# A change to a kernel

A Trainium2 kernel in raw Bass. Each change is traced through the code before it is run; then its result is given, and at the end why.

## The reference

~~~python
import numpy as np
import jax
import jax.numpy as jnp
def _softmax(x, axis=-1):
    return jax.nn.softmax(x, axis=axis)
def _gelu(x):
    return jax.nn.gelu(x, approximate=True)
def _silu(x):
    return jax.nn.silu(x)
def _sigmoid(x):
    return jax.nn.sigmoid(x)
def _layernorm(x, axis=-1, eps=1e-05):
    m = jnp.mean(x, axis=axis, keepdims=True)
    v = jnp.var(x, axis=axis, keepdims=True)
    return (x - m) / jnp.sqrt(v + eps)
def _scatter_add(tgt, idx, src, axis=0):
    return tgt.at[idx].add(src)
def _segment_sum(src, seg, n):
    return jax.ops.segment_sum(src, seg, n)
kernel_name = 'mk_rec_standalone_d1_rec_r8_cd14e1'
def setup_inputs(seed: int=0):
    np.random.seed(seed)
    _w = jnp.asarray
    def _rec_inputs():
        import jax
        import jax.numpy as jnp
        _rk = jax.random.key(seed)
        r_F = -7.10856e-05 + 0.999911 * jax.random.normal(jax.random.fold_in(_rk, 1), (2048, 64, 128), jnp.float32)
        return r_F
    r_F = _rec_inputs()
    def _L0_rec_setup():
        import jax, jax.numpy as jnp
        import numpy as np
        B, NF, D = (1024, 64, 128)
        key = jax.random.key(seed)
        k1, k2, k3, k4 = jax.random.split(key, 4)
        F = jax.random.normal(k1, (B, NF, D), dtype=jnp.float32)
        W = jax.random.normal(k2, (NF, NF, D), dtype=jnp.float32) * 0.05
        K_w = jax.random.normal(k3, (D, D), dtype=jnp.float32) * (1.0 / np.sqrt(D))
        Q_w = jax.random.normal(k4, (D, D), dtype=jnp.float32) * (1.0 / np.sqrt(D))
        return {'F': F, 'W': W, 'K_w': K_w, 'Q_w': Q_w}
    _L0_rec_all = _L0_rec_setup()
    _L0_rec_in = {k: v for k, v in _L0_rec_all.items() if k in ('W', 'K_w', 'Q_w')}
    del _L0_rec_all
    return {'r_F': r_F, 'L0_rec_W': _L0_rec_in['W'], 'L0_rec_K_w': _L0_rec_in['K_w'], 'L0_rec_Q_w': _L0_rec_in['Q_w']}
def reference(r_F, L0_rec_W, L0_rec_K_w, L0_rec_Q_w):
    import jax
    import jax.numpy as jnp
    def _L0_rec_ref(F, W, K_w, Q_w):
        import jax, jax.numpy as jnp
        import numpy as np
        B, NF, D = (1024, 64, 128)
        Kf = jnp.einsum('bjd,ed->bje', F, K_w)
        S = jnp.einsum('bid,bjd->bij', F, Kf)
        out = jnp.einsum('bij,ijd->bid', S, W)
        out = out + jnp.einsum('bid,ed->bie', F, Q_w)
        return out
    y = _L0_rec_ref(r_F, L0_rec_W, L0_rec_K_w, L0_rec_Q_w)
    return y
_drawn_inputs = setup_inputs
def setup_inputs(seed=0):
    import zlib
    import numpy as np
    out = dict(_drawn_inputs(seed))
    spreads = {}
    factors = {}
    for name, (base, spread) in spreads.items():
        noise = np.random.default_rng([zlib.crc32(name.encode()), seed]).standard_normal(out[name].shape)
        drawn = base * np.exp(spread * noise) if base else spread * noise
        out[name] = jnp.asarray(drawn.astype(out[name].dtype))
    for name, factor in factors.items():
        out[name] = (out[name] * factor).astype(out[name].dtype)
    return out
~~~

## The kernel

This version passes the check below.

~~~python
from contextlib import ExitStack
import concourse.bass as bass
from concourse import mybir
F32 = mybir.dt.float32
F32R = mybir.dt.float32r
ALU = mybir.AluOpType
COPY = mybir.ActivationFunctionType.Copy
P = 128
D = 128
N = 64
B = 2048
TILES = B // P
UNITS = 8
UB = P // UNITS
TOK = UB * N
KP = UB // 2
HALF = N // 2
IR = HALF // UNITS
BANK = 512
CK = BANK // (2 * N)
CHUNKS = UNITS * TOK // BANK
FIRST = 4
PIECES = FIRST * TOK // BANK
PAIRS = UNITS // 2
RING = 6
SPLIT = 3
OBUF = 5
WARM = 8
FILL = {2: 50}
FILL.update((t, 108) for t in range(3, TILES))
BOTH = [v for v in range(FIRST, TILES * UNITS) if v in (4, 5) or v >= UNITS and v % UNITS in (0, 4, 6)]
def build(nc, f_0, f_t, k_t, q_t, w, out):
    with ExitStack() as ctx:
        def sbuf(name, shape, dt=F32):
            return ctx.enter_context(nc.sbuf_tensor(name, shape, dt))
        def psum(name, shape):
            return ctx.enter_context(nc.psum_tensor(name, shape, F32))
        def sem(name):
            return ctx.enter_context(nc.semaphore(name))
        f_ring = sbuf("f_ring", [D, RING, 2, KP, 2, N])
        f_hi = sbuf("f_hi", [D, SPLIT, TOK], F32R)
        f_lo = sbuf("f_lo", [D, SPLIT, TOK], F32R)
        kf = sbuf("kf", [D, UNITS, KP, 2, N])
        s_t = sbuf("s_t", [P, HALF, P])
        w_sb = sbuf("w_sb", [P, HALF, D])
        q_out = sbuf("q_out", [D, 2, N, P])
        o_sb = sbuf("o_sb", [D, OBUF, 2, IR * P])
        k_raw, q_raw = s_t[:, 0, :], s_t[:, 1, :]
        k_hi = sbuf("k_hi", [D, D], F32R)
        k_lo = sbuf("k_lo", [D, D], F32R)
        q_hi = sbuf("q_hi", [D, D], F32R)
        q_lo = sbuf("q_lo", [D, D], F32R)
        zeros = f_hi[:, 2, 0:BANK]
        ps = psum("ps", [P, 8, BANK])
        f_half = [sem(f"f_half{n}") for n in range(4)]
        f_first = [sem(f"f_first{n}") for n in range(PIECES)]
        f_in = [sem(f"f_in{n}") for n in range(RING)]
        k_in, q_in, w_in = sem("k_in"), sem("q_in"), sem("w_in")
        o_stored = [sem(f"o_stored{n}") for n in range(OBUF)]
        zeros_done = sem("zeros_done")
        khi_done, klo_done = sem("khi_done"), sem("klo_done")
        qhi_done, qlo_done = sem("qhi_done"), sem("qlo_done")
        fhi_first, fhi_dve, flo_first = sem("fhi_first"), sem("fhi_dve"), sem("flo_first")
        fhi_done, flo_done = sem("fhi_done"), sem("flo_done")
        k_done, kf_copied = sem("k_done"), sem("kf_copied")
        q_done, q_copied = sem("q_done"), sem("q_copied")
        s_done, s_copied, s_copied_act = sem("s_done"), sem("s_copied"), sem("s_copied_act")
        o_done, out_done, out_half = sem("o_done"), sem("out_done"), sem("out_half")
        def wait(eng, semaphore, count):
            if count > 0:
                eng.wait_ge(semaphore, count)
        def f_cols(c):
            return f_ring[:, c // 4, c // 2 % 2, c % 2 * CK:(c % 2 + 1) * CK, :, :].rearrange("d k h i -> d (k h i)")
        def f_half_cols(h):
            return f_ring[:, 0, 0, h * (CK // 2):(h + 1) * (CK // 2), :, :].rearrange("d k h i -> d (k h i)")
        def half_cols(h):
            return slice(h * (BANK // 2), (h + 1) * (BANK // 2))
        def piece_cols(c):
            return slice(c % 2 * BANK, (c % 2 + 1) * BANK)
        def f_unit(v):
            return f_ring[:, v // 2 % RING, v % 2, :, :, :].rearrange("d k h i -> d (k h i)")
        def f_loads(v):
            return v // 2 // RING + (1 if v // 2 % RING >= 2 else 0)
        def scores_of(p):
            return ps[:, 2 * p:2 * p + 2, :].rearrange("p e (k s m) -> p s m (e k)", k=KP, s=2)
        def same_cols(p):
            return slice(2 * p * KP, 2 * (p + 1) * KP)
        def cross_cols(p):
            return slice(N + 2 * p * KP, N + 2 * (p + 1) * KP)
        def scores_of_unit(e):
            return ps[:, e, :].rearrange("p (k s m) -> p s m k", k=KP, s=2)
        def same_unit(e):
            return slice(e * KP, (e + 1) * KP)
        def cross_unit(e):
            return slice(N + e * KP, N + (e + 1) * KP)
        lower, upper = slice(0, N), slice(N, P)
        block = ctx.enter_context(nc.Block())
        @block.sync
        def _(sp):
            def load_half(h):
                sp.dma_start(f_half_cols(h), f_0[h // 2, :, half_cols(h % 2)]).then_inc(f_half[h], 16)
            def load_first(c):
                sp.dma_start(f_cols(c), f_0[c, :, :]).then_inc(f_first[c], 16)
            def load_f(p):
                sp.dma_start(f_ring[:, p % RING, :, :, :, :].rearrange("d u k h i -> d (u k h i)"),
                             f_t[p, :, :]).then_inc(f_in[p % RING], 16)
            def store(t, k):
                n = t * UNITS + k
                sp.wait_ge(out_done, n + 1)
                sp.dma_start(out[t, k, :, :],
                             o_sb[:, n % OBUF, :, :].rearrange("d s n -> d (s n)")).then_inc(o_stored[n % OBUF], 16)
            load_half(0)
            load_half(2)
            load_half(3)
            for c in range(2, PIECES):
                load_first(c)
            for p in range(2, RING):
                load_f(p)
            sp.dma_start(w_sb[:, :, :].rearrange("j m d -> j (m d)"), w).then_inc(w_in, 16)
            for t in range(TILES):
                if t >= 1:
                    for k in range(4, UNITS):
                        store(t - 1, k)
                if t < TILES - 1:
                    for k in range(4):
                        store(t, k)
            t = TILES - 1
            slot = t * UNITS % OBUF
            sp.wait_ge(out_half, 1)
            sp.dma_start(out[t, 0, :, 0:IR * P], o_sb[:, slot, 0, :]).then_inc(o_stored[slot], 16)
            sp.wait_ge(out_done, t * UNITS + 1)
            sp.dma_start(out[t, 0, :, IR * P:2 * IR * P], o_sb[:, slot, 1, :]).then_inc(o_stored[slot], 16)
            for k in range(1, UNITS):
                store(t, k)
            for n in range(OBUF):
                uses = len(range(n, TILES * UNITS, OBUF)) + (1 if n == slot else 0)
                sp.wait_ge(o_stored[n], 16 * uses)
        @block.scalar
        def _(act):
            def split_half(h):
                act.wait_ge(f_half[h], 16)
                nc.scalar.activation(f_hi[:, 0, half_cols(h)], f_half_cols(h), COPY).then_inc(fhi_first, 1)
            def split_first(c):
                act.wait_ge(f_first[c], 16)
                wait(act, q_done, 2 * (c // 2 - SPLIT) + 2)
                nc.scalar.activation(f_hi[:, c // 2 % SPLIT, piece_cols(c)], f_cols(c), COPY).then_inc(fhi_first, 1)
            def split_f(v):
                if v >= TILES * UNITS:
                    return
                act.wait_ge(f_in[v // 2 % RING], 16 * f_loads(v))
                act.wait_ge(q_done, 2 * (v - SPLIT) + 2)
                nc.scalar.activation(f_hi[:, v % SPLIT, :], f_unit(v), COPY).then_inc(fhi_done, 1)
            def copy_kf(t, c):
                act.wait_ge(k_done, t * CHUNKS + c + 1)
                nc.scalar.activation(kf[:, c // 2, c % 2 * CK:(c % 2 + 1) * CK, :, :].rearrange("d k h i -> d (k h i)"),
                                     ps[:, 2 * c % 8, :], COPY).then_inc(kf_copied, 1)
            def copy_q(t, c):
                act.wait_ge(q_done, t * CHUNKS + c + 1)
                if c == 0:
                    wait(act, out_done, (t - 1) * UNITS)
                at = c * CK
                nc.scalar.activation(
                    q_out[:, t % 2, :, :].rearrange("d i (h b) -> d i h b", h=2)[:, :, :, at:at + CK],
                    ps[:, (2 * c + 1) % 8, :].rearrange("d (k h i) -> d i h k", k=CK, h=2),
                    COPY).then_inc(q_copied, 1)
            def copy_s(t, p):
                act.wait_ge(s_done, t * UNITS + 2 * p + 2)
                src, same, cross = scores_of(p), same_cols(p), cross_cols(p)
                nc.scalar.activation(s_t[:, :, same], src[:, 0, :, :], COPY)
                nc.scalar.activation(s_t[upper, :, cross], src[lower, 1, :, :], COPY)
                nc.scalar.activation(s_t[lower, :, cross], src[upper, 1, :, :], COPY).then_inc(s_copied_act, 1)
            def load_next(t, j):
                p = t * PAIRS + j + RING
                if p < TILES * PAIRS:
                    act.wait_ge(s_done, t * UNITS + 2 * j + 2)
                    act.dma_start(f_ring[:, p % RING, :, :, :, :].rearrange("d u k h i -> d (u k h i)"),
                                  f_t[p, :, :]).then_inc(f_in[p % RING], 16)
            act.dma_start(k_raw, k_t).then_inc(k_in, 16)
            act.dma_start(f_half_cols(1), f_0[0, :, half_cols(1)]).then_inc(f_half[1], 16)
            act.dma_start(q_raw, q_t).then_inc(q_in, 16)
            act.wait_ge(k_in, 16)
            nc.scalar.activation(k_hi[:, :], k_raw, COPY).then_inc(khi_done, 1)
            split_half(0)
            split_half(1)
            act.wait_ge(q_in, 16)
            nc.scalar.activation(q_hi[:, :], q_raw, COPY).then_inc(qhi_done, 1)
            split_half(2)
            split_half(3)
            copy_kf(0, 0)
            copy_q(0, 0)
            split_first(3)
            copy_kf(0, 1)
            copy_q(0, 1)
            copy_kf(0, 2)
            split_first(5)
            copy_q(0, 2)
            copy_kf(0, 3)
            copy_q(0, 3)
            split_first(7)
            for c in range(4, CHUNKS):
                copy_kf(0, c)
                copy_q(0, c)
                if c == 7:
                    split_f(6)
                if c == 9:
                    split_f(7)
                if c == 13:
                    split_f(9)
            split_f(10)
            for t in range(1, TILES):
                copy_s(t - 1, 1)
                copy_s(t - 1, 3)
                load_next(t - 1, 0)
                for c in range(CHUNKS):
                    copy_kf(t, c)
                    copy_q(t, c)
                    if c in (3, 7, 11):
                        load_next(t - 1, c // 4 + 1)
                    if c % 4 == 1:
                        split_f(t * UNITS + 3 + c // 2)
                split_f((t + 1) * UNITS + 2)
            t, e = TILES - 1, UNITS - 1
            copy_s(t, 1)
            copy_s(t, 2)
            act.wait_ge(s_done, t * UNITS + e + 1)
            src, same, cross = scores_of_unit(e), same_unit(e), cross_unit(e)
            nc.scalar.activation(s_t[:, :, same], src[:, 0, :, :], COPY)
            nc.scalar.activation(s_t[upper, :, cross], src[lower, 1, :, :], COPY)
            nc.scalar.activation(s_t[lower, :, cross], src[upper, 1, :, :], COPY).then_inc(s_copied_act, 1)
        @block.vector
        def _(dve):
            def low_half(h):
                dve.wait_ge(fhi_first, h + 1)
                nc.vector.tensor_tensor(f_lo[:, 0, half_cols(h)], f_half_cols(h), f_hi[:, 0, half_cols(h)].bitcast(F32),
                                        ALU.subtract).then_inc(flo_first, 1)
            def low_piece(c):
                slot, cols = c // 2 % SPLIT, piece_cols(c)
                nc.vector.tensor_tensor(f_lo[:, slot, cols], f_cols(c), f_hi[:, slot, cols].bitcast(F32),
                                        ALU.subtract).then_inc(flo_first, 1)
            def low_first(c):
                dve.wait_ge(fhi_first, (c + 7) // 2)
                low_piece(c)
            def both_first(c):
                dve.wait_ge(f_first[c], 16)
                wait(dve, q_done, 2 * (c // 2 - SPLIT) + 2)
                if c == 4:
                    dve.wait_ge(k_done, 1)
                nc.vector.tensor_copy(f_hi[:, c // 2 % SPLIT, piece_cols(c)], f_cols(c)).then_inc(fhi_dve, 1)
                dve.wait_ge(fhi_dve, c // 2)
                low_piece(c)
            def low_unit(v):
                nc.vector.tensor_tensor(f_lo[:, v % SPLIT, :], f_unit(v), f_hi[:, v % SPLIT, :].bitcast(F32),
                                        ALU.subtract).then_inc(flo_done, 1)
            def low_f(v):
                if v >= TILES * UNITS:
                    return
                dve.wait_ge(fhi_done, sum(1 for x in range(FIRST, v + 1) if x not in BOTH))
                low_unit(v)
            def both_f(v):
                if v >= TILES * UNITS:
                    return
                dve.wait_ge(f_in[v // 2 % RING], 16 * f_loads(v))
                dve.wait_ge(q_done, 2 * (v - SPLIT) + 2)
                nc.vector.tensor_copy(f_hi[:, v % SPLIT, :], f_unit(v)).then_inc(fhi_dve, 1)
                dve.wait_ge(fhi_dve, 3 + sum(1 for x in BOTH if x <= v))
                low_unit(v)
            def copy_s(t, p):
                dve.wait_ge(s_done, t * UNITS + 2 * p + 2)
                src, same, cross = scores_of(p), same_cols(p), cross_cols(p)
                nc.vector.tensor_copy(s_t[:, :, same], src[:, 0, :, :])
                nc.vector.tensor_copy(s_t[upper, :, cross], src[lower, 1, :, :])
                nc.vector.tensor_copy(s_t[lower, :, cross], src[upper, 1, :, :]).then_inc(s_copied, 1)
            def sum_out(t, k):
                n = t * UNITS + k
                dve.wait_ge(o_done, n + 1)
                if k == 0:
                    dve.wait_ge(q_copied, (t + 1) * CHUNKS)
                again = 1 if n - OBUF == (TILES - 1) * UNITS else 0
                wait(dve, o_stored[n % OBUF], (n // OBUF + again) * 16)
                bank = 2 * k % 8
                nc.vector.tensor_tensor(
                    o_sb[:, n % OBUF, :, :], ps[:, bank:bank + 2, :],
                    q_out[:, t % 2, :, :].rearrange("d (s m) b -> d s (m b)", s=2)[:, :, k * IR * P:(k + 1) * IR * P],
                    ALU.add).then_inc(out_done, 1)
            def half_sum(k, half):
                t, bank = TILES - 1, 2 * k % 8
                n = t * UNITS + k
                return nc.vector.tensor_tensor(
                    o_sb[:, n % OBUF, half, :], ps[:, bank + half, :],
                    q_out[:, t % 2, half * HALF + k * IR:half * HALF + (k + 1) * IR, :].rearrange("d m b -> d (m b)"),
                    ALU.add)
            nc.vector.memset(zeros.bitcast(F32), 0.0).then_inc(zeros_done, 1)
            dve.wait_ge(khi_done, 1)
            nc.vector.tensor_tensor(k_lo[:, :], k_raw, k_hi[:, :].bitcast(F32),
                                    ALU.subtract).then_inc(klo_done, 1)
            low_half(0)
            low_half(1)
            dve.wait_ge(qhi_done, 1)
            nc.vector.tensor_tensor(q_lo[:, :], q_raw, q_hi[:, :].bitcast(F32),
                                    ALU.subtract).then_inc(qlo_done, 1)
            low_half(2)
            low_half(3)
            for c in range(2, PIECES, 2):
                both_first(c)
                low_first(c + 1)
            both_f(4)
            both_f(5)
            low_f(6)
            low_f(7)
            both_f(8)
            low_f(9)
            for t in range(TILES - 1):
                v = (t + 1) * UNITS
                copy_s(t, 0)
                low_f(v + 2)
                copy_s(t, 2)
                low_f(v + 3)
                both_f(v + 4)
                low_f(v + 5)
                both_f(v + 6)
                low_f(v + 7)
                both_f(v + 8)
                low_f(v + 9)
                for k in range(UNITS):
                    sum_out(t, k)
            t = TILES - 1
            copy_s(t, 0)
            e = UNITS - 2
            dve.wait_ge(s_done, t * UNITS + e + 1)
            src, same, cross = scores_of_unit(e), same_unit(e), cross_unit(e)
            nc.vector.tensor_copy(s_t[:, :, same], src[:, 0, :, :])
            nc.vector.tensor_copy(s_t[upper, :, cross], src[lower, 1, :, :])
            nc.vector.tensor_copy(s_t[lower, :, cross], src[upper, 1, :, :]).then_inc(s_copied, 1)
            n = t * UNITS
            dve.wait_ge(o_done, n + 1)
            dve.wait_ge(q_copied, TILES * CHUNKS)
            dve.wait_ge(o_stored[n % OBUF], n // OBUF * 16)
            half_sum(0, 0).then_inc(out_half, 1)
            half_sum(0, 1).then_inc(out_done, 1)
            for k in range(1, UNITS):
                sum_out(t, k)
        @block.tensor
        def _(pe):
            def three(dst, w_hi, w_lo, hi, lo):
                nc.tensor.matmul(dst, w_hi[:, :], hi, start=True, stop=False)
                nc.tensor.matmul(dst, w_hi[:, :], lo, start=False, stop=False)
                return nc.tensor.matmul(dst, w_lo[:, :], hi, start=False, stop=True)
            def k_product(c):
                three(ps[:, 2 * c % 8, :], k_hi, k_lo, f_hi[:, c // 2 % SPLIT, piece_cols(c)],
                      f_lo[:, c // 2 % SPLIT, piece_cols(c)]).then_inc(k_done, 1)
            def q_product(c):
                three(ps[:, (2 * c + 1) % 8, :], q_hi, q_lo, f_hi[:, c // 2 % SPLIT, piece_cols(c)],
                      f_lo[:, c // 2 % SPLIT, piece_cols(c)]).then_inc(q_done, 1)
            def k_halves(c):
                for h in range(2):
                    pe.wait_ge(flo_first, 2 * c + h + 1)
                    ins = three(ps[:, 2 * c, half_cols(h)], k_hi, k_lo, f_hi[:, 0, half_cols(2 * c + h)],
                                f_lo[:, 0, half_cols(2 * c + h)])
                ins.then_inc(k_done, 1)
            def project(t):
                for c in range(CHUNKS):
                    n = t * CHUNKS + c
                    if n < 2:
                        k_halves(n)
                        if n == 0:
                            pe.wait_ge(qlo_done, 1)
                        q_product(n)
                        continue
                    if n < PIECES:
                        pe.wait_ge(flo_first, n + 3)
                    elif n % 2 == 0:
                        pe.wait_ge(flo_done, n // 2 - FIRST + 1)
                    if c >= 4:
                        pe.wait_ge(kf_copied, n - 3)
                    elif t >= 1:
                        pe.wait_ge(s_copied_act if c % 2 else s_copied, (t - 1) * 2 + c // 2 + 1)
                    k_product(n)
                    if c >= 4:
                        pe.wait_ge(q_copied, n - 3)
                    q_product(n)
                    for x in range(FILL.get(t, 0) * c // CHUNKS, FILL.get(t, 0) * (c + 1) // CHUNKS):
                        pe.wait_ge(zeros_done, 1)
            def scores(t, e):
                v = t * UNITS + e
                for k in range(KP):
                    for h in range(2):
                        rows = f_ring[:, v // 2 % RING, v % 2, k, h, :].rearrange("d (s m) -> d s m", s=2)
                        if h:
                            rows = rows[:, ::-1, :]
                        ins = nc.tensor.matmul(ps[h * N:(h + 1) * N, e, k * N:(k + 1) * N],
                                               kf[:, e, k, h, :], rows, start=True, stop=True)
                ins.then_inc(s_done, 1)
            def scores_tile(t):
                for e in range(UNITS):
                    if t == 0:
                        pe.wait_ge(kf_copied, max(2 * e + 2, 13 + e // 2))
                        if e % 2:
                            pe.wait_ge(q_copied, 13 + e // 2)
                    elif e % 2 == 0:
                        pe.wait_ge(out_done, (t - 1) * UNITS + 5 + e // 2)
                    scores(t, e)
            def row_block(t, k):
                bank = 2 * k % 8
                for x in range(IR):
                    m = k * IR + x
                    for s in range(2):
                        half = slice(s * N, (s + 1) * N)
                        cols = s_t[half, m, :].rearrange("p (h b) -> p h b", h=2)
                        if s:
                            cols = cols[:, ::-1, :]
                        ins = nc.tensor.matmul(ps[:, bank + s, x * P:(x + 1) * P], w_sb[half, m, :], cols,
                                               start=True, stop=True)
                ins.then_inc(o_done, 1)
            def rows_tile(t):
                if t == 0:
                    pe.wait_ge(w_in, 16)
                if t == TILES - 1:
                    pe.wait_ge(s_copied, 2 * t + 2)
                    pe.wait_ge(s_copied_act, 2 * t + 3)
                for k in range(UNITS):
                    if k >= 4:
                        pe.wait_ge(out_done, t * UNITS + k - 3)
                    elif t < TILES - 1:
                        pe.wait_ge(kf_copied, (t + 1) * CHUNKS + 13 + k)
                        pe.wait_ge(q_copied, (t + 1) * CHUNKS + 13 + k)
                    row_block(t, k)
            pe.wait_ge(zeros_done, 1)
            for n in range(WARM):
                nc.tensor.matmul(ps[:, 0, :], zeros[:, 0:P], zeros, start=True, stop=True)
            pe.wait_ge(klo_done, 1)
            project(0)
            for t in range(TILES):
                scores_tile(t)
                if t < TILES - 1:
                    project(t + 1)
                rows_tile(t)
def kernel(r_F, L0_rec_W, L0_rec_K_w, L0_rec_Q_w):
    import numpy as np
    import concourse.bacc as bacc
    from concourse.bass_utils import run_bass_kernel_spmd
    f = np.asarray(r_F).reshape(B // (2 * UB), 2 * TOK, D)
    arrays = {
        "f_0": np.ascontiguousarray(f[:2].reshape(PIECES, BANK, D).transpose(0, 2, 1)),
        "f_t": np.ascontiguousarray(f.transpose(0, 2, 1)),
        "k_t": np.ascontiguousarray(np.asarray(L0_rec_K_w).T),
        "q_t": np.ascontiguousarray(np.asarray(L0_rec_Q_w).T),
        "w": np.ascontiguousarray(np.asarray(L0_rec_W).reshape(2, HALF, N, D).transpose(0, 2, 1, 3)).reshape(P, HALF * D),
    }
    nc = bacc.Bacc("TRN2", target_bir_lowering=False, num_devices=1, dynamic_dma_scratch_size=1024)
    args = [nc.dram_tensor(n, a.shape, F32, kind="ExternalInput").ap() for n, a in arrays.items()]
    out = nc.dram_tensor("out", (TILES, UNITS, D, 2 * IR * P), F32, kind="ExternalOutput").ap()
    build(nc, *args, out)
    r = run_bass_kernel_spmd(nc, [arrays], core_ids=[0])
    o = np.asarray(r.results[0]["out"]).reshape(TILES, UNITS, D, 2, IR, 2, N)
    return np.ascontiguousarray(o.transpose(0, 6, 5, 3, 1, 4, 2)).reshape(B, N, D)
~~~

## The check

Each version is built for the chip and then run in the instruction-level simulator with its race detector on. The run must end, and the outputs must be finite and agree with the reference within bounds. A version can fail by a data race, a semaphore race, a deadlock, NaN or inf, wrong values, a read of memory that it has not written, or a refusal by the build. The simulator fills memory that was never written with NaN and refuses most reads of bytes that still belong to an earlier tile.

## Change 1, to the kernel above

~~~diff
--- before.py
+++ after.py
@@ -25,9 +25,11 @@
 RING = 6
 SPLIT = 3
 OBUF = 5
-WARM = 8
+WARM = 7
+LATE = 2
 FILL = {2: 50}
-FILL.update((t, 108) for t in range(3, TILES))
+FILL.update((t, 108) for t in range(3, TILES - 1))
+FILL[TILES - 1] = 108
 BOTH = [v for v in range(FIRST, TILES * UNITS) if v in (4, 5) or v >= UNITS and v % UNITS in (0, 4, 6)]
 def build(nc, f_0, f_t, k_t, q_t, w, out):
     with ExitStack() as ctx:
@@ -50,7 +52,7 @@
         k_lo = sbuf("k_lo", [D, D], F32R)
         q_hi = sbuf("q_hi", [D, D], F32R)
         q_lo = sbuf("q_lo", [D, D], F32R)
-        zeros = f_hi[:, 2, 0:BANK]
+        zeros = f_hi[:, 2, 0:P]
         ps = psum("ps", [P, 8, BANK])
         f_half = [sem(f"f_half{n}") for n in range(4)]
         f_first = [sem(f"f_first{n}") for n in range(PIECES)]
@@ -66,6 +68,9 @@
         q_done, q_copied = sem("q_done"), sem("q_copied")
         s_done, s_copied, s_copied_act = sem("s_done"), sem("s_copied"), sem("s_copied_act")
         o_done, out_done, out_half = sem("o_done"), sem("out_done"), sem("out_half")
+        def q_bank(c):
+            late = c - (TILES * CHUNKS - LATE)
+            return ps[:, late if late >= 0 else (2 * c + 1) % 8, :]
         def wait(eng, semaphore, count):
             if count > 0:
                 eng.wait_ge(semaphore, count)
@@ -110,7 +115,7 @@
                 sp.dma_start(out[t, k, :, :],
                              o_sb[:, n % OBUF, :, :].rearrange("d s n -> d (s n)")).then_inc(o_stored[n % OBUF], 16)
             load_half(0)
-            load_half(2)
+            load_half(1)
             load_half(3)
             for c in range(2, PIECES):
                 load_first(c)
@@ -161,7 +166,7 @@
                 at = c * CK
                 nc.scalar.activation(
                     q_out[:, t % 2, :, :].rearrange("d i (h b) -> d i h b", h=2)[:, :, :, at:at + CK],
-                    ps[:, (2 * c + 1) % 8, :].rearrange("d (k h i) -> d i h k", k=CK, h=2),
+                    q_bank(t * CHUNKS + c).rearrange("d (k h i) -> d i h k", k=CK, h=2),
                     COPY).then_inc(q_copied, 1)
             def copy_s(t, p):
                 act.wait_ge(s_done, t * UNITS + 2 * p + 2)
@@ -176,8 +181,8 @@
                     act.dma_start(f_ring[:, p % RING, :, :, :, :].rearrange("d u k h i -> d (u k h i)"),
                                   f_t[p, :, :]).then_inc(f_in[p % RING], 16)
             act.dma_start(k_raw, k_t).then_inc(k_in, 16)
-            act.dma_start(f_half_cols(1), f_0[0, :, half_cols(1)]).then_inc(f_half[1], 16)
             act.dma_start(q_raw, q_t).then_inc(q_in, 16)
+            act.dma_start(f_half_cols(2), f_0[1, :, half_cols(0)]).then_inc(f_half[2], 16)
             act.wait_ge(k_in, 16)
             nc.scalar.activation(k_hi[:, :], k_raw, COPY).then_inc(khi_done, 1)
             split_half(0)
@@ -213,7 +218,8 @@
                 load_next(t - 1, 0)
                 for c in range(CHUNKS):
                     copy_kf(t, c)
-                    copy_q(t, c)
+                    if t < TILES - 1 or c < CHUNKS - LATE:
+                        copy_q(t, c)
                     if c in (3, 7, 11):
                         load_next(t - 1, c // 4 + 1)
                     if c % 4 == 1:
@@ -227,6 +233,8 @@
             nc.scalar.activation(s_t[:, :, same], src[:, 0, :, :], COPY)
             nc.scalar.activation(s_t[upper, :, cross], src[lower, 1, :, :], COPY)
             nc.scalar.activation(s_t[lower, :, cross], src[upper, 1, :, :], COPY).then_inc(s_copied_act, 1)
+            for c in range(CHUNKS - LATE, CHUNKS):
+                copy_q(t, c)
         @block.vector
         def _(dve):
             def low_half(h):
@@ -349,13 +357,17 @@
                 three(ps[:, 2 * c % 8, :], k_hi, k_lo, f_hi[:, c // 2 % SPLIT, piece_cols(c)],
                       f_lo[:, c // 2 % SPLIT, piece_cols(c)]).then_inc(k_done, 1)
             def q_product(c):
-                three(ps[:, (2 * c + 1) % 8, :], q_hi, q_lo, f_hi[:, c // 2 % SPLIT, piece_cols(c)],
+                three(q_bank(c), q_hi, q_lo, f_hi[:, c // 2 % SPLIT, piece_cols(c)],
                       f_lo[:, c // 2 % SPLIT, piece_cols(c)]).then_inc(q_done, 1)
             def k_halves(c):
-                for h in range(2):
-                    pe.wait_ge(flo_first, 2 * c + h + 1)
-                    ins = three(ps[:, 2 * c, half_cols(h)], k_hi, k_lo, f_hi[:, 0, half_cols(2 * c + h)],
-                                f_lo[:, 0, half_cols(2 * c + h)])
+                for h in range(2 * c, 2 * c + 2):
+                    dst, cols = ps[:, 2 * c, half_cols(h % 2)], half_cols(h)
+                    pe.wait_ge(fhi_first, h + 1)
+                    nc.tensor.matmul(dst, k_hi[:, :], f_hi[:, 0, cols], start=True, stop=False)
+                    pe.wait_ge(klo_done, 1)
+                    nc.tensor.matmul(dst, k_lo[:, :], f_hi[:, 0, cols], start=False, stop=False)
+                    pe.wait_ge(flo_first, h + 1)
+                    ins = nc.tensor.matmul(dst, k_hi[:, :], f_lo[:, 0, cols], start=False, stop=True)
                 ins.then_inc(k_done, 1)
             def project(t):
                 for c in range(CHUNKS):
@@ -377,7 +389,8 @@
                     k_product(n)
                     if c >= 4:
                         pe.wait_ge(q_copied, n - 3)
-                    q_product(n)
+                    if t < TILES - 1 or c < CHUNKS - LATE:
+                        q_product(n)
                     for x in range(FILL.get(t, 0) * c // CHUNKS, FILL.get(t, 0) * (c + 1) // CHUNKS):
                         pe.wait_ge(zeros_done, 1)
             def scores(t, e):
@@ -415,6 +428,9 @@
                 if t == 0:
                     pe.wait_ge(w_in, 16)
                 if t == TILES - 1:
+                    pe.wait_ge(s_copied, 2 * t + 1)
+                    for c in range(CHUNKS - LATE, CHUNKS):
+                        q_product(t * CHUNKS + c)
                     pe.wait_ge(s_copied, 2 * t + 2)
                     pe.wait_ge(s_copied_act, 2 * t + 3)
                 for k in range(UNITS):
@@ -422,12 +438,11 @@
                         pe.wait_ge(out_done, t * UNITS + k - 3)
                     elif t < TILES - 1:
                         pe.wait_ge(kf_copied, (t + 1) * CHUNKS + 13 + k)
-                        pe.wait_ge(q_copied, (t + 1) * CHUNKS + 13 + k)
+                        pe.wait_ge(q_copied, min((t + 1) * CHUNKS + 13 + k, TILES * CHUNKS - LATE))
                     row_block(t, k)
             pe.wait_ge(zeros_done, 1)
             for n in range(WARM):
-                nc.tensor.matmul(ps[:, 0, :], zeros[:, 0:P], zeros, start=True, stop=True)
-            pe.wait_ge(klo_done, 1)
+                nc.tensor.matmul(ps[:, 0, :], zeros, zeros.unsqueeze(1).broadcast_to([D, BANK // P, P]), start=True, stop=True)
             project(0)
             for t in range(TILES):
                 scores_tile(t)
~~~

### Trace

1. Hunks in order.
- Constants: WARM 8 to 7, LATE = 2 is new, and FILL keeps 108 for tiles 3 to 15.
- `zeros` shrinks to `f_hi[:, 2, 0:P]`.
- `q_bank(c)` is new. With TILES*CHUNKS = 256, chunks 254 and 255 go to banks 0 and 1; all others keep `(2 * c + 1) % 8`.
- SP loads halves 0, 1, 3. ACT loads k, q, then half 2.
- `copy_q` reads `q_bank`. In tile 15 the copies of chunks 14 and 15 move after the last score copies.
- `q_product` writes `q_bank`.
- `k_halves` waits on `fhi_first`, `klo_done` and `flo_first` separately, with its terms reordered.
- `project(15)` skips the last two q products. `rows_tile(15)` issues them after `s_copied` >= 31.
- The `q_copied` wait in `rows_tile` is capped at 254.
- Warm matmuls use a broadcast `zeros`, and the general `klo_done` wait is removed.

2. FILL: tiles 3 to 14 by update and tile 15 by assignment give the same table as before. These entries only add satisfied waits on `zeros_done`.

3. Are the half loads complete? `f_half_cols(1)` receives `f_0[0, :, half_cols(1)]` through `load_half(1)`. Half 2 receives `f_0[1, :, half_cols(0)]`, which equals `f_0[h // 2]` with h = 2. Each `f_half[h]` gets one +16, and `split_half(h)` waits for 16. ACT issues its three DMAs before its first wait, so no cycle forms.

4. Warm-up reads. The memset writes 128 columns, and the stationary and moving operands read only those 128. The moving operand is [128, 4, 128] with a zero step, so 512 output columns fit one bank. Repeating a read is harmless. How the builder checks `unsqueeze` and `broadcast_to` is not printed. The later writer of these bytes, `both_first(4)`, has `dve.wait_ge(k_done, 1)`, and that increment follows all seven warm matmuls on PE. Piece 5 takes columns 512 to 1023 of slot 2 and is disjoint.

5. Does the removed `klo_done` wait leave `k_hi` unguarded? The first real matmul waits `fhi_first` >= 1. That is incremented by `split_half(0)`, an ACT instruction after the activation that writes `k_hi`. The Trainium skill (PSUM page) states that the ScalarE queue is strict FIFO, and the increment rides on a later completed ACT instruction. `k_lo` is read only after `pe.wait_ge(klo_done, 1)`. `f_lo` is read after `flo_first` >= h+1.

For chunk 0, h = 0, 1; for chunk 1, h = 2, 3, with `fhi_first` 3 and 4. `q_product(1)` reads both halves of `f_lo` after `flo_first` >= 4. `q_product(0)` keeps `qlo_done`, which DVE reaches only after `qhi_done`. Each half's start closes over the bank after the previous half's group has ended, so no open partial sum is lost.

6. Middle tile, for instance t = 7: `q_bank` gives the odd bank, both q calls happen as before, and the cap does not bind. Nothing changes.

7. Tile 15 projection. PE issues q products up to n = 253. For c = 14 and 15 the waits are `q_copied` >= 251 and 252, while ACT supplies 254. Does any split need the missing `q_done` counts? The largest is v = 127: 2*124+2 = 250. So no split stalls. Unit 127 sits in slot 1 and nothing overwrites it afterwards, because later v values return early; its operands remain for the late products.

8. `rows_tile(14)`: the `q_copied` waits are 253, 254, 254, 254.
- k = 0 writes banks 0, 1; chunk 12 used bank 1 and is covered by 253.
- k = 1 uses bank 3, from chunk 13, covered by 254.
- k = 2 uses bank 5; chunk 14 no longer goes there, and chunk 10 is long copied.
- k = 3 uses bank 7, likewise from chunk 11.
The `kf_copied` waits 253 to 256 remain, so the even banks and `kf` are covered too. The cap also avoids waiting for a copy that comes only later.

9. Late products against scores. `scores(15, 0)` and `(15, 1)` write banks 0 and 1. DVE `copy_s(15, 0)` reads them and raises `s_copied` to 31. PE has `pe.wait_ge(s_copied, 2 * t + 1)` = 31 before writing chunks 254 and 255 into banks 0 and 1. Those writes are ordered after the score reads.

10. Can the late part deadlock? ACT does `copy_s(15,1)`, `copy_s(15,2)`, then unit 7, reaching `s_copied_act` = 33, and only then `copy_q(15,14)` and `copy_q(15,15)`, waiting `q_done` 255 and 256. PE supplies those after `s_copied` 31. DVE supplies 31 and 32 from `s_done` alone, then waits `q_copied` = 256. No circle appears.

11. Who protects banks 0 and 1 until ACT has read them? After the two products PE executes `pe.wait_ge(s_copied, 2 * t + 2)` (32) and `pe.wait_ge(s_copied_act, 2 * t + 3)` (33). Then comes k = 0: `if k >= 4` is false, and `elif t < TILES - 1` is false for t = 15, so `row_block(15, 0)` starts at once. Its bank is 2*0%8 = 0, and `ps[:, bank + s, ...]` writes banks 0 and 1.

The increment to 33 comes from ACT's last score copy, which precedes both `copy_q` calls in ACT's queue. It says nothing about their completion.

12. Could another semaphore close this? DVE's `dve.wait_ge(q_copied, TILES * CHUNKS)` holds back only `half_sum` and what follows it on DVE, and PE first waits on `out_done` at k = 4. PE's last `q_copied` wait was at most 254. So ACT's reads of bank 0 (chunk 254) and bank 1 (chunk 255) have no order against PE's start=True writes there. This is a write-after-read race in the same banks and quadrants. The Trainium skill says such a TensorE write beside a ScalarE read is an unarbitrated collision, and wrong q values could also follow.

13. Timing does not hide it: both engines are released around the same event, `s_copied_act` = 33, with the ACT copies just starting as PE begins its row matmuls.

14. Weighing: startup changes, load swaps and tile 14 caps close. The missing wait between `copy_q(15,14)`/`copy_q(15,15)` and `row_block(15,0)` exists on every schedule, and a race detector should report it before output comparison. A build objection to the broadcast operand is the lesser risk. The forecast is a data race on PSUM banks 0 and 1.

Verdict before the run: it fails with a data race (chance of passing: 4 in 100).

### Result

The version failed with a data race.

~~~text
PsumBankConflict: PSUM bank conflict (core 0): PE WRITE(ps) and the earlier Activation READ(ps) both use PSUM bank 0, partitions 0-31, and nothing orders them: the earlier instruction is Activation instruction #757 and engine PE is only synchronized with Activation instructions through #756.
Prior Instruction I-1867 : ACT Activation wait:S[q_done]>=255 out=[dt.float32@q_out_set+8248:[[16384, 128], [64, 128], [1, 4]]] in=[dt.float32@ps_set:[[4096, 128], [1, 64], [64, 2], [128, 4]], 0, 1, 0] func=ActivationFunctionType.Copy  update:S[q_copied]++1
Current Instruction I-9675 :  PE Matmult wait:S[s_copied_act]>=33 out=[dt.float32@ps_set:[[4096, 128], [1, 128]]] in=[dt.float32@s_t_set:[[4096, 64], [1, 128]], dt.float32@w_sb_set:[[4096, 64], [1, 128]]] start_tensor_calc=True stop_tensor_calc=True tile_size=(64, 128) tile_position=(0, 0) 
~~~

## Trying a fix

Steps 11 and 12 found this fault: Activation #757, waiting `q_done` >= 255, is `copy_q(15, 14)` reading bank 0. The PE Matmult is `row_block(15, 0)`, released by `s_copied_act` >= 33, which reaches only #756. Both late copies must be counted first: `q_copied` >= 256.

~~~diff
--- before.py
+++ after.py
@@ -434,4 +434,5 @@
                     pe.wait_ge(s_copied, 2 * t + 2)
                     pe.wait_ge(s_copied_act, 2 * t + 3)
+                    pe.wait_ge(q_copied, TILES * CHUNKS)
                 for k in range(UNITS):
                     if k >= 4:
~~~

The 256th `q_copied` increment comes from the last late copy, so the reads of banks 0 and 1 both precede `row_block(15, 0)`. No cycle forms: PE issues chunks 254 and 255 before this wait, and the score copies ahead of them in ACT need only `s_done`. The remaining risk is a second fault hidden behind this one; the counts 31, 32, 33 and the operands of unit 127 recount cleanly, so a pass is likely. Chance of passing: 94 in 100.

The patched version passed the check.

The run confirms that the build, the race detector and the comparison with the reference accept the patched version; it was not run on a chip. The wait cures the fault, since both late reads finish before banks 0 and 1 are rewritten. It gives up the overlap of ACT's two late copies with the first row blocks of tile 15. Late products in banks 2 and 3, issued only after ACT's `copy_s(15, 1)` has read the scores there and with their copies awaited at k = 1, would likely keep part of it; that was not run.

## Why change 1 failed

The rule that decides the case is in the Trainium skill (PSUM page): a TensorE write with a ScalarE read on one bank and quadrant is a collision, and the reader mostly gets wrong data. In the passing kernel both copies preceded ACT's score copies, and `rows_tile(14)` waited on `q_copied` up to 256. On a chip the two accesses could overlap and collide; no chip run is shown.

The trace in hindsight. Steps 11 and 12 decided it, and they hold: the first found the unordered writes, the second closed the other routes through `q_copied` and `out_done`.

Recounted: the `rows_tile(14)` waits 253, 254, 254, 254; the split wait 250 for unit 127; `s_copied` 31 and 32; `s_copied_act` 33. All hold.

The broadcast operand's legality, left open in step 4, is settled for build and simulator: the failing version ran as far as tile 15, and the patched version keeps the operand and passes. The conflict on bank 1 was not reported by a run of its own, and the wrong q values of step 12 were not seen in a run.

To carry over. When a PSUM evacuation is moved later on its engine, check that the next writer of that bank on another engine is ordered after it, by a wait for a count that the evacuation itself raises or one that is raised only after it has completed. A count raised by an instruction earlier in that engine's queue does not cover it.
